# A change to a kernel

A Trainium2 kernel in raw Bass. Each change is traced through the code before it is run; then its result is given, and at the end why.

## The inputs

From the reference program:

~~~python
kernel_name = 'mk_flamingo_gated_d1_seqx_r4_825e32'
~~~

The reference program's inputs, by name, type and shape:

~~~text
x: float32 [4, 512, 512]
ctx_1024: float32 [4, 512, 256]
g_xattn: float32 [1]
g_ffn: float32 [1]
L0_xattn_Wq: float32 [128, 256]
L0_xattn_bq: float32 [128]
L0_xattn_Wk: float32 [128, 256]
L0_xattn_bk: float32 [128]
L0_ffn_W_up: float32 [2048, 512]
L0_ffn_W_gate: float32 [2048, 512]
L0_ffn_W_down: float32 [512, 2048]
~~~

## The kernel

This version passes the check below. Parts that the changes do not touch are left out, as marked.

~~~python
from contextlib import ExitStack
import concourse.bass as bass
from concourse import mybir
def gated_block_kernel(nc, x, xT, first, ctxT, wqkT, wugT, wdT, x1_dram, out):
    F32, F16, BF16, F8 = mybir.dt.float32, mybir.dt.float16, mybir.dt.bfloat16, mybir.dt.float8e4
    ALU, ACT, AX = mybir.AluOpType, mybir.ActivationFunctionType, mybir.AxisListType
    P = 128
    NB, ROWS, DM = x.shape
    NC = ctxT.shape[2]
    KD = DM // P
    NT = ROWS // P
    NE = wdT.shape[1]
    WCOLS = NE * KD * P
    NABS = 4
    ACOLS = WCOLS // NABS
    NU = NE // 2
    NN = 2 * NU
# ... lines 18 to 28 left out
    with stack:
# ... lines 30 to 33 left out
        x_sb = sb("x_sb", [P, NB * NT * DM])
        xt_flat = sb("xt_sb", [P, NT * KD * P])
        sh = sb("sh", [P, 4 * 2048])
        w_sb = sb("w_sb", [P, 2 * WCOLS])
        xf = sb("xf", [P, NB * KD * ROWS])
        xb_hi = sb("xb_hi", [P, 7 * 1024], F16)
        xb_lo = sb("xb_lo", [P, 7 * 1024], F16)
        t3_flat = sb("t3_sb", [P, 1024])[:, :]
        t3_sb = t3_flat.rearrange("p (i n) -> p i n", i=4)
        c21 = sb("c21", [P, ROWS])
        early = sb("early", [P, 1024])[:, :]
# ... lines 45 to 66 left out
        su, kap0, kap, c0, c1, c_out = (cut(1) for _ in range(6))
# ... lines 68 to 72 left out
        h_ring = [sh[:, s * 2048:(s + 1) * 2048].bitcast(F16) for s in range(4)]
        t_d = x_sb[:, 2 * NT * DM:4 * NT * DM].bitcast(BF16)
        w_f32 = w_sb[:, :].rearrange("p (u m c) -> p u m c", u=NU, m=2)
        wbf = w_sb[:, :].bitcast(BF16).rearrange("p (u m c) -> p u m c", u=NU, m=2)
# ... lines 77 to 79 left out
        pair = [stack.enter_context(nc.psum_tensor(f"pair{j}", [P, 1024], F32)) for j in range(4)]
# ... lines 81 to 84 left out
        ps_c = (pair[0], pair[3])
# ... lines 86 to 95 left out
        d_tb = {blk: sem(f"d_tb{blk}") for blk in ("B11", "B21", "B22", "T1", "T2", "T3", "T4")}
# ... lines 97 to 107 left out
        s_inv, s_round, s_tern, s_sum = (sem(n) for n in ("s_inv", "s_round", "s_tern", "s_sum"))
        s_beld, s_td, s_dround, s_tda = (sem(n) for n in ("s_beld", "s_td", "s_dround", "s_tda"))
        s_th, s_tl = sem("s_th"), sem("s_tl")
        s_t1, s_t2, s_t3, s_t4 = (sem(n) for n in ("s_t1", "s_t2", "s_t3", "s_t4"))
        s_p = {j: sem(f"s_p{j}") for j in range(1, 8)}
# ... lines 113 to 115 left out
        s_mul = {c: sem(f"s_mul{c}") for c in ("11", "12", "21", "22")}
        s_hi = {c: sem(f"s_hi{c}") for c in ("11", "12", "21", "22")}
        s_lo = {c: sem(f"s_lo{c}") for c in ("11", "12", "21", "22")}
        SUMS = ("S1", "S2", "S3", "S4")
        s_sh = {c: sem(f"s_sh{c}") for c in SUMS}
        s_shi = {c: sem(f"s_shi{c}") for c in SUMS}
        s_slo = {c: sem(f"s_slo{c}") for c in SUMS}
        s_tw, s_fin, s_ef = sem("s_tw"), sem("s_fin"), sem("s_ef")
        s_half = sem("s_half")
        s_ss, s_ts, s_mp, s_xe = (sem(n) for n in ("s_ss", "s_ts", "s_mp", "s_xe"))
        s_dt, s_ev, s_shift = sem("s_dt"), sem("s_ev"), sem("s_shift")
        A11, A12, A21, A22, S1, S2, S4, S3 = range(8)
        T_ORDER = ("B11", "B21", "T3", "T1", "T2", "B22", "T4")
        T_ORDER_B = ("T3", "B11", "B21", "T1", "T2", "B22", "T4")
# ... lines 130 to 138 stand in the diff
                 (13, "11"): (4, 0), (13, "22"): (4, 2), (13, "S1"): (4, 4), (13, "S3"): (4, 6),
                 (13, "21"): (5, 0), (13, "S4"): (5, 2), (14, "S2"): (5, 4), (14, "S3"): (5, 6),
                 (14, "S4"): (6, 0), (15, "S2"): (6, 2), (15, "S3"): (6, 4), (15, "S4"): (6, 6)}
        OPERAND = {1: "11", 2: "21", 3: "S4", 4: "22", 5: "S1", 6: "S2", 7: "S3"}
        WEIGHT = {1: (0, 0), 2: (1, 0), 3: (1, 1), 4: "T4", 5: "T1", 6: "T2", 7: "T3"}
        TARGET = {1: (0, 0), 2: (0, 0), 3: (0, 1), 4: (1, 0), 5: (1, 1), 6: (0, 1), 7: (1, 1)}
        def t_done(n, blk):
            return T_ORDER.index(blk) + 1 if n < NU else 7 + T_ORDER_B.index(blk) + 1
        def x_tile(b, i):
            return x_sb[:, (b * NT + i) * DM:(b * NT + i + 1) * DM]
# ... lines 149 to 156 left out
        def in_tiles(block):
            return block.rearrange("p (i n) -> p i n", i=NT)
        def xb_block(lo, blk):
            return (xb_hi, xb_lo)[lo][:, T_BLK[blk] * 1024:(T_BLK[blk] + 1) * 1024]
        def d_tb_done(n, blk):
            return 32 if n < NU else 64
        def f16_half(block, h):
            return in_tiles(block.bitcast(F16)[:, h * 1024:(h + 1) * 1024])
        def stage(n, blk, lo):
# ... lines 166 to 171 left out
                return in_tiles(xb_block(lo, ("T4", "T2")[j - 1]))
            if blk == "T3":
                return in_tiles(spare(5, lo))
            home, h = {("B11", 0): (early, 0), ("B11", 1): (x_half[2, 0], 0), ("B21", 0): (early, 1), ("B21", 1): (t3_flat, 0),
# ... lines 176 to 204 left out
        def x_sum(b, k):
            home = xf[:, 6144:8192] if b == 0 else xb_hi[:, 1024:5120].bitcast(F32)
# ... lines 207 to 224 left out
        def spare(u, m):
            return w_sb[:, :].bitcast(F16).rearrange("p (u m c) -> p u m c", u=NU, m=2)[:, u, m, UC:2 * UC]
        def h_part(n, c, lo):
            o = (HSLOT[c] + 4 * lo) * 512
            return h_ring[n % 4][:, o:o + 512]
        def sum_f32(n, c):
            if n < G0:
                k = SUMS.index(c)
                return spare(k // 2, k % 2).bitcast(F32)
            return xf[:, 4096 + SUMS.index(c) * 512:4096 + (SUMS.index(c) + 1) * 512]
        def freed(n, c, lo):
# ... lines 236 to 283 stand in the diff
                return bank[t][:, 0:256]
            if j == 2:
                return bank[(6, 7, 4, 5, 6)[t]][:, 0:256 if t < NT - 1 else 128]
            return bank[4 + t // 2][:, (t % 2) * 256:(t % 2 + 1) * 256]
# ... lines 288 to 291 left out
        def fin_rows(g, j, t):
            b, c = TARGET[j]
# ... lines 294 to 299 left out
        def hold(eng, s, value):
            eng.wait_ge(s, value)
            eng.nop(nofuse=True)
        block = stack.enter_context(nc.Block())
        @block.sync
        def _(sp):
# ... lines 306 to 359 left out
            def stage_down(c):
# ... lines 361 to 364 left out
                else:
                    sp.wait_ge(s_tda, c - 1)
                sp.dma_start(xt_flat[:, :], down_cols(c)).then_inc(d_dw, 16)
            def transpose_block(n, blk):
                sp.wait_ge(s_th, t_done(n, blk))
                sp.wait_ge(s_tl, t_done(n, blk))
                if n == 0 and blk in ("T2", "T4"):
                    sp.wait_ge(d_tb[{"T2": "T1", "T4": "T2"}[blk]], 32)
                if n == 0 and blk == "T3":
                    sp.wait_ge(s_abs, 2 * NABS)
                if n == NU:
                    sp.wait_ge(s_p[P_OF[blk]], NU)
                for lo in range(2):
                    to = xb_block(lo, blk).rearrange("p (g t) -> p g t", g=8)
                    sp.dma_start_transpose(to, stage(n, blk, lo)).then_inc(d_tb[blk], 16)
# ... lines 380 to 405 left out
            for h in range(2):
                sp.wait_ge(s_ef, fin_done(2, 4, 2 * h + 1))
# ... lines 408 to 411 left out
                for b in range(2):
                    sp.wait_ge(d_half[b], 32 * (h + 1))
                    at = (b * NT + 2 * h) * DM
                    sp.dma_start(x_sb[:, at:at + 2 * DM].rearrange("p (i n) -> p i n", i=2),
                                 x1_dram[b, 2 * h:2 * h + 2].rearrange("i p n -> p i n")).then_inc(d_re[b], 16)
            for j in (7, 3, 4, 2):
                b, c = TARGET[j]
                for t in range(NT + (j == 2)):
                    lo, hi = fin_cols(1, j, t)
                    row = min(t, NT - 1) * P
                    sp.wait_ge(s_ef, fin_done(1, j, t))
# ... lines 423 to 425 left out
        def _(pool):
# ... lines 427 to 453 left out
            def rstd1_two(b, h):
# ... lines 455 to 461 left out
                pool.tensor_scalar(km1[:, g:g + 2], km1[:, g:g + 2], -1.0, 0.0, ALU.mult, ALU.add).then_inc(s_r1, 2)
# ... lines 463 to 467 left out
            def x_sum_1(b):
                for i in range(NT):
                    pool.wait_ge(*xt_in(b, i))
                pool.tensor_tensor(x_sum(b, 0), x_quarter(b, 1, 0), x_quarter(b, 1, 1), ALU.add).then_inc(s_ss, 1)
# ... lines 472 to 495 left out
            def sum_1(u):
                hold(pool, s_tern, u + 1)
                if u == 2:
                    hold(pool, s_half, 1)
                pool.tensor_tensor(a_blk(u, S1), a_blk(u, A21), a_blk(u, A22), ALU.add, saturate=False).then_inc(s_sum, 1)
            def sum_2(u):
                hold(pool, s_sum, 4 * u + 1)
                pool.tensor_tensor(a_blk(u, S2), a_blk(u, S1), a_blk(u, A11), ALU.subtract, saturate=False).then_inc(s_sum, 1)
            def sum_4(u):
                hold(pool, s_sum, 4 * u + 2)
                pool.tensor_tensor(a_blk(u, S4), a_blk(u, A12), a_blk(u, S2), ALU.subtract, saturate=False).then_inc(s_sum, 1)
            def sum_3(u):
                pool.tensor_tensor(a_blk(u, S3), a_blk(u, A11), a_blk(u, A21), ALU.subtract, saturate=False).then_inc(s_sum, 1)
# ... lines 509 to 541 left out
            for b in range(NS, NB - 1):
                for i in range(NT):
# ... lines 544 to 548 left out
                    if b == 2 and i == 0:
# ... lines 550 to 552 left out
                        pool.tensor_scalar(su[:, :], scale[:, 0:1], 1.0 / XS, 0.0, ALU.mult, ALU.add).then_inc(s_coef, 1)
# ... lines 554 to 570 left out
            pool.tensor_tensor(c_out[:, :], c1[:, :], tanh_sb[:, 1:2], ALU.mult).then_inc(s_coef, 1)
            def h_of(n, c):
                return cb(n, c)[:, 0:512]
            def low_s(n, c):
                hold(pool, s_shi[c], n - GB + 1)
                pool.tensor_tensor(part(n, c, 1), sum_f32(n, c), part(n, c, 0), ALU.subtract).then_inc(s_slo[c], 1)
            def h_sum_3(n):
                if n == G0:
                    for blk in ("B11", "B21", "T1", "T2", "B22", "T3", "T4"):
                        pool.wait_ge(d_tb[blk], d_tb_done(NU, blk))
                hold(pool, s_mul["12"], n + 1)
                if n > GB:
                    hold(pool, s_slo["S3"], n - GB)
                pool.tensor_tensor(sum_f32(n, "S3"), h_of(n, "11"), h_of(n, "12"), ALU.subtract).then_inc(s_sh["S3"], 1)
            def h_sum_1(n):
                hold(pool, s_mul["22"], n + 1)
                if n > GB:
                    hold(pool, s_slo["S1"], n - GB)
                pool.tensor_tensor(sum_f32(n, "S1"), h_of(n, "12"), h_of(n, "22"), ALU.add).then_inc(s_sh["S1"], 1)
            def h_sum_2(n):
                hold(pool, s_sh["S3"], n - GB + 1)
                if n > GB:
                    hold(pool, s_slo["S2"], n - GB)
                pool.tensor_tensor(sum_f32(n, "S2"), h_of(n, "22"), sum_f32(n, "S3"), ALU.subtract).then_inc(s_sh["S2"], 1)
            def h_sum_4(n):
                hold(pool, s_mul["21"], n + 1)
                hold(pool, s_sh["S2"], n - GB + 1)
                if n > GB:
                    hold(pool, s_slo["S4"], n - GB)
                pool.tensor_tensor(sum_f32(n, "S4"), h_of(n, "21"), sum_f32(n, "S2"), ALU.subtract).then_inc(s_sh["S4"], 1)
            def block_t2():
                hold(pool, s_tl, t_done(NU, "T1"))
                pool.tensor_tensor(xf_half(3, 0), xf_half(3, 1), xf_half(3, 0), ALU.subtract).then_inc(s_t2, 1)
# ... lines 604 to 609 stand in the diff
            sum_3(3)
            sum_1(4)
            sum_2(4)
            sum_4(4)
            sum_3(4)
            sum_1(5)
# ... lines 616 to 625 stand in the diff
            sum_4(7)
            sum_3(7)
            block_t2()
            h_sum_1(6)
            h_sum_2(6)
            block_t4()
            low_s(6, "S3")
            h_sum_4(6)
            low_s(6, "S4")
            h_sum_3(7)
            h_sum_1(7)
            h_sum_2(7)
            low_s(7, "S3")
            h_sum_4(7)
# ... lines 640 to 683 left out
        def _(pe):
# ... lines 685 to 715 left out
            def mix(b, i):
# ... lines 717 to 723 left out
                at = at_batch(b)
# ... lines 725 to 752 left out
            def total(lo, hi, count, at):
                pe.wait_ge(s_abs, count)
                pe.matmul(at[:, 0:hi - lo], ones[:, :], wabs[:, lo:hi], start=True, stop=True).then_inc(s_tot, 1)
# ... lines 756 to 820 left out
            def product(n, j, dst, a, blk, start):
                u = n % NU
                if n % NU == 0:
                    pe.wait_ge(d_tb[blk], d_tb_done(n, blk))
# ... lines 825 to 833 left out
                last.then_inc(s_p[j], 1)
            def product1(n):
                if n < NU:
# ... lines 837 to 841 left out
                elif n == 1:
                    pe.wait_ge(s_at, NG)
                    pe.wait_ge(s_red, 4)
                else:
# ... lines 846 to 855 stand in the diff
                    pe.wait_ge(s_exp, NG)
                else:
                    pe.wait_ge(s_c["11"], n)
                product(n, 2, ps_y, A12, "B21", True)
            def product5(n):
# ... lines 861 to 864 left out
                if n < NU:
                    pe.wait_ge(s_sum, 4 * n + 1)
                product(n, 5, ps_z, S1, "T1", True)
# ... lines 868 to 885 left out
            def expand(dst, units, b, i, first, last, lo_col=0, hi_col=DM):
                for n in units:
                    for r in range(2):
# ... lines 889 to 893 left out
                        else:
                            pe.wait_ge(s_tda, e // 4)
# ... lines 896 to 901 left out
            def down_tile(n, i):
                q, h = (n - 3) // 2, (n - 3) % 2
                if i < 2:
                    pe.wait_ge(s_mul["21"], n)
                else:
                    pe.wait_ge(s_ev, 4 * (n - 3) + i - 1)
                expand(ps_c[(n - 1) % 2][:, (i % 2) * 512:(i % 2 + 1) * 512], (2 * q, 2 * q + 1), h, i, True, True)
            def final(g, j, t, units, first, last):
                c, w = OPERAND[j], WEIGHT[j]
                if t == 0:
                    ready, count = hidden_ready(units[-1], c)
# ... lines 913 to 922 stand in the diff
                                        start=first and u == units[0] and lo == 0 and not (side and t % 2 == 1),
                                        stop=last and u == units[-1] and lo == 1, skip_group_check=True)
                if last:
                    ins.then_inc(s_fin, 1)
# ... lines 927 to 936 stand in the diff
            product6(0)
            product3(0)
            product7(0)
# ... lines 940 to 992 left out
            down_tile(6, 0)
            down_tile(6, 1)
            down_tile(6, 2)
            down_tile(6, 3)
            product7(6)
            product1(7)
            product2(7)
            product5(7)
# ... lines 1001 to 1010 stand in the diff
            product5(8)
# ... lines 1012 to 1073 stand in the diff
            between(0, 1, 0)
            product3(12)
            between(0, 5, 0)
            between(0, 6, 0)
# ... lines 1078 to 1127 left out
            pe.wait_ge(s_c["12"], NN)
            for t in range(NT):
                final(1, 5, t, ends, True, False)
            pe.wait_ge(s_c["11"], NN)
            pe.wait_ge(s_ef, 14 * NT)
            for t in range(NT):
                final(1, 1, t, ends + (n,), True, True)
            for t in range(NT):
                pe.wait_ge(s_ef, fin_done(1, 1, t))
# ... lines 1137 to 1141 left out
            for t in range(NT):
                pe.wait_ge(s_ef, fin_done(1, 6, t))
                final(1, 7, t, ends + (n,), False, True)
            for t in range(NT):
                pe.wait_ge(s_ef, fin_done(1, 5, t | 1))
                final(1, 3, t, ends + (n,), False, True)
            for t in range(NT):
                pe.wait_ge(s_ef, fin_done(1, 7, t))
                final(1, 4, t, ends + (n,), False, True)
            pe.wait_ge(s_mul["21"], NN)
            for t in range(NT + 1):
                if t > 1:
                    pe.wait_ge(s_ef, fin_done(1, 3, 1) if t == 2 else fin_done(1, 3, 3) if t == 3 else fin_done(1, 2, 0))
                final(1, 2, t, ends + (n,), True, True)
        @block.scalar
        def _(act):
            def sum_abs(m, c):
                act.wait_ge(d_w[m][c], 16)
                if m < 2:
                    src = w_f32[:, 2 * c:2 * c + 2, m, :]
                else:
                    src = xf[:, (2 if c == 0 else 3) * ACOLS:(3 if c == 0 else 4) * ACOLS]
# ... lines 1164 to 1206 left out
            def high_t(n, blk, src):
                before = ({"B22": "B11", "T3": "B21", "T2": "T3"} if n < NU else
                          {"B22": "B11", "T2": "B11", "T4": "B21"}).get(blk)
                if before:
                    act.wait_ge(d_tb[before], d_tb_done(n, before))
                act.activation(stage(n, blk, 0), src, ACT.Copy).then_inc(s_th, 1)
# ... lines 1213 to 1306 left out
            def silu(n, c):
                if c == "21":
                    act.wait_ge(s_p[4], n + 1)
                    if n > 0:
                        act.wait_ge(s_lo["21"], n)
                    if n > GB:
                        act.wait_ge(s_sh["S4"], n - GB)
                    src = ps_c[n % 2][:, 0:512]
                else:
                    act.wait_ge(s_c[c], n + 1)
                    src = cb(n, c)[:, 0:512]
                if n == 0:
                    act.wait_ge(s_coef, 1)
                act.activation(cb(n, c)[:, 0:512], src, ACT.Silu, scale=su[:, :]).then_inc(s_silu[c], 1)
# ... lines 1321 to 1329 stand in the diff
                before(n, c)
# ... lines 1331 to 1340 stand in the diff
                if n == 0:
                    act.wait_ge(s_tl, t_done(0, "T2"))
                    act.wait_ge(s_t4, 1)
                else:
                    act.wait_ge(s_lo["11"], n)
                if n > GB:
                    act.wait_ge(s_sh["S3"], n - GB)
                act.activation(cb(n, "11"), ps_c[n % 2][:, :], ACT.Copy).then_inc(s_cp1, 1)
            def copy_u2(n):
                act.wait_ge(s_p[6], n + 1)
                if n == 0:
                    act.wait_ge(s_tl, t_done(0, "T4"))
                else:
                    act.wait_ge(s_lo["12"], min(n, GB))
                if n > GB:
                    act.wait_ge(s_sh["S1"], n - GB)
                act.activation(cb(n, "12"), ps_c[n % 2][:, :], ACT.Copy).then_inc(s_cu2, 1)
            def copy_5(n):
                act.wait_ge(s_p[5], n + 1)
                if n == 0:
                    act.wait_ge(s_tl, t_done(0, "T1"))
                elif n == 1:
                    act.wait_ge(s_tl, t_done(0, "B22"))
                else:
                    act.wait_ge(s_lo["22"], n - 1)
                if n > GB + 1:
                    act.wait_ge(s_sh["S2"], n - GB - 1)
# ... lines 1368 to 1374 stand in the diff
                    .then_inc(s_shift, 1)
            def round_down(c):
                act.wait_ge(d_dw, 16 * (c + 1))
                act.wait_ge(s_inv, 2)
                act.activation(xt_flat[:, :], xt_flat[:, :], ACT.Identity, bias=magic, scale=inv[:, 2:3])\
                    .then_inc(s_dround, 1)
            def sign_down(c):
                act.wait_ge(s_dround, c)
                act.wait_ge(d_spill, 16 * 8)
                act.wait_ge(s_x2n, NG if c > 1 else 3 * NT)
                act.activation(t_d[:, c * ACOLS:(c + 1) * ACOLS], xt_flat[:, :], ACT.Sign, bias=nmagic).then_inc(s_tda, 1)
            def block_high(n, blk):
                if n == 0:
                    act.wait_ge(s_t4, 1)
                    act.wait_ge(s_tl, t_done(0, "T3"))
# ... lines 1390 to 1396 left out
                elif blk == "T1":
                    act.wait_ge(s_t1, 2)
                    act.wait_ge(s_tl, t_done(NU, "T3"))
# ... lines 1400 to 1403 left out
                src = {"B11": (2, 0), "B21": (2, 1), "T1": (3, 0), "T2": (3, 0), "B22": (3, 1), "T4": (2, 1)}
# ... lines 1405 to 1464 left out
            round_down(1)
            high_h(3, "22")
            high_h(4, "11")
            copy_u2(4)
# ... lines 1469 to 1477 stand in the diff
            high_h(4, "22")
            sign_unit(6)
# ... lines 1480 to 1500 stand in the diff
            sign_unit(7)
            block_high(NU, "T1")
            sign_down(2)
            copy_1(7)
# ... lines 1505 to 1510 left out
            high_s(6, "S3")
# ... lines 1512 to 1514 left out
            high_s(6, "S2")
            block_high(NU, "T2")
# ... lines 1517 to 1521 left out
            block_high(NU, "B22")
            high_s(6, "S4")
            round_down(3)
            block_high(NU, "T4")
            silu(7, "22")
            high_s(7, "S3")
            copy_1(8)
            copy_5(8)
            silu(8, "11")
            silu(7, "21")
            copy_u2(8)
            high_s(7, "S1")
            high_s(7, "S2")
            silu(8, "12")
            sign_down(3)
            high_h(7, "22")
            high_h(8, "11")
            shift(1, 0)
            high_s(7, "S4")
            high_h(7, "21")
            silu(8, "22")
            high_s(8, "S3")
            shift(1, 1)
            silu(8, "21")
            copy_5(9)
            high_s(8, "S1")
            copy_1(9)
            high_h(8, "22")
            high_h(8, "21")
            high_s(8, "S2")
            silu(9, "11")
            copy_u2(9)
            high_s(8, "S4")
# ... lines 1555 to 1659 left out
        def _(dve):
# ... lines 1661 to 1676 left out
            def make_x1(b, i):
                hold(dve, s_r1, b * NT + i + 1)
                dve.wait_ge(s_xm, (b - NS) * NT + i + 1)
                dve.scalar_tensor_tensor(x_tile(b, i), ps_x[i % 2], tr1_of(b, i), x_tile(b, i),
                                         ALU.mult, ALU.add).then_inc(s_x1, 1)
            def add_mixed(b, j):
                lh, mh = MIX_TO[j]
                hold(dve, s_r1, b * NT + 2 * lh + 2)
                for i in range(2):
# ... lines 1686 to 1689 left out
                    dve.scalar_tensor_tensor(cols, mix_bank(j)[:, i * 256:(i + 1) * 256], tr1_of(b, 2 * lh + i), cols,
                                             ALU.mult, ALU.add).then_inc(s_xe, 1)
# ... lines 1692 to 1702 left out
            def norm_x1(b, i):
# ... lines 1704 to 1707 left out
                at = b % 2 * NT + i
                dve.tensor_scalar(xn_tile(b, i), rows(x_tile(b, i)), mv2[:, at, 0:1], r2[:, at:at + 1],
                                  ALU.subtract, ALU.mult).then_inc(s_x2n, 1)
            def weight_scale(lo, hi, at, before):
                dve.wait_ge(s_tot, 1 if lo == 0 else 2)
                dve.tensor_reduce(wred[:, lo:hi], at[:, 0:(hi - lo) * NABS].rearrange("p (m c) -> p m c", m=hi - lo),
                                  AX.X, ALU.add).then_inc(s_red, 1)
# ... lines 1715 to 1719 left out
                dve.tensor_scalar(thr[:, lo:hi], scale[:, lo:hi], 0.5, None, ALU.mult).then_inc(s_red, 1)
                dve.tensor_scalar(nthr[:, lo:hi], scale[:, lo:hi], -0.5, None, ALU.mult).then_inc(s_thr, 1)
            def low_t(n, blk, src):
                hold(dve, s_th, t_done(n, blk))
                dve.tensor_tensor(stage(n, blk, 1), src, stage(n, blk, 0), ALU.subtract).then_inc(s_tl, 1)
            dve.wait_ge(s_bias, 1)
            hold(dve, s_proj0, 3)
            dve.tensor_scalar(q_sb[:, 0:P], ps_q[:, 0:P], bqk_sb[:, 0:1], None, ALU.add).then_inc(s_q0, 1)
            row_max(0, 0)
            for i in range(NT):
# ... lines 1730 to 1732 left out
                if i > 0:
                    hold(dve, s_rz, i + 1)
                    dve.tensor_scalar(p_rows(0, i), p_rows(0, i), rz[:, i:i + 1], None, ALU.mult).then_inc(s_pn0, 1)
# ... lines 1736 to 1784 left out
            for b in range(NS, NB):
                last = b == NB - 1
                for i in range(NT):
# ... lines 1788 to 1810 left out
                    if b == 2:
# ... lines 1812 to 1815 left out
                        if i == 3:
                            hold(dve, s_t1, 1)
                            hold(dve, s_tl, t_done(0, "B11"))
                            dve.tensor_tensor(xf_half(0, 0), t3_sb, xf_half(0, 0), ALU.add).then_inc(s_t2, 1)
# ... lines 1820 to 1827 left out
            def add_11(n):
                dve.wait_ge(s_p[2], n + 1)
                hold(dve, s_cp1, n + 1)
                dve.tensor_tensor(cb(n, "11"), ps_y[:, :], cb(n, "11"), ALU.add).then_inc(s_c["11"], 1)
            def add_12(n):
                dve.wait_ge(s_p[3], n + 1)
                hold(dve, s_cu2, n + 1)
                dve.tensor_tensor(cb(n, "12"), ps_z[:, :], cb(n, "12"), ALU.add).then_inc(s_c["12"], 1)
            def add_22(n):
                dve.wait_ge(s_p[7], n + 1)
                hold(dve, s_cp5, n + 1)
                dve.tensor_tensor(cb(n, "22"), ps_c[n % 2][:, :], cb(n, "22"), ALU.add).then_inc(s_c["22"], 1)
            def make_h(n, c):
                hold(dve, s_silu[c], n + 1)
                gate = ps_c[n % 2][:, 512:1024] if c == "21" else cb(n, c)[:, 512:1024]
                dve.scalar_tensor_tensor(cb(n, c)[:, 0:512], cb(n, c)[:, 0:512], kap[:, :], gate,
                                         ALU.mult, ALU.mult).then_inc(s_mul[c], 1)
            def low_h(n, c):
                hold(dve, s_hi[c], n + 1)
                dve.tensor_tensor(part(n, c, 1), shaped(n, c, cb(n, c)[:, 0:512]), part(n, c, 0), ALU.subtract)\
                    .then_inc(s_lo[c], 1)
            def low_s(n, c):
                hold(dve, s_shi[c], n - GB + 1)
                dve.tensor_tensor(part(n, c, 1), shaped(n, c, sum_f32(n, c)), part(n, c, 0), ALU.subtract)\
                    .then_inc(s_slo[c], 1)
            def ternary_below(e):
# ... lines 1854 to 1860 left out
                dve.tensor_scalar(t_tmp, xt_flat[:, e * DM:(e + 1) * DM], nthr[:, 2:3], None, ALU.is_lt).then_inc(s_beld, 1)
            def ternary_above(e):
                hold(dve, s_beld, e + 1)
                dve.scalar_tensor_tensor(t_d[:, e * DM:(e + 1) * DM], xt_flat[:, e * DM:(e + 1) * DM], thr[:, 2:3], t_tmp,
                                         ALU.is_gt, ALU.subtract).then_inc(s_td, 1)
            def evict(k, at, b, i):
# ... lines 1867 to 1874 stand in the diff
                q, h = (n - 3) // 2, (n - 3) % 2
                evict(4 * (n - 3) + i, ps_c[(n - 1) % 2][:, (i % 2) * 512:(i % 2 + 1) * 512], h, i)
            def final_evict(g, j, t):
# ... lines 1878 to 1906 stand in the diff
            def weights_t2(g):
                hold(dve, s_tw, 4 * (1, 2, 0)[g] + 2)
                dve.tensor_tensor(down_t(g, "T2"), down_td(g, 1, 1), down_t(g, "T1"), ALU.subtract).then_inc(s_tw, 1)
            def weights_t4(g):
                hold(dve, s_tw, 4 * (1, 2, 0)[g] + 3)
                dve.tensor_tensor(down_t(g, "T4"), down_td(g, 1, 0), down_t(g, "T2"), ALU.subtract).then_inc(s_tw, 1)
# ... lines 1913 to 1915 left out
            def block_t3():
                hold(dve, s_x2n, NG)
                dve.wait_ge(d_tb["T4"], d_tb_done(0, "T4"))
                dve.tensor_tensor(t3_sb, xf_half(3, 1), xf_half(3, 0), ALU.subtract).then_inc(s_t3, 1)
            def block_low(blk):
                if blk in ("B11", "T2"):
                    hold(dve, *{"B11": (s_t1, 2), "T2": (s_t4, 2)}[blk])
                src = {"B11": (2, 0), "B21": (2, 1), "T1": (3, 0), "T2": (3, 0), "B22": (3, 1), "T4": (2, 1)}
# ... lines 1924 to 1997 left out
            evict_half(4, 0)
            low_h(3, "12")
            low_h(4, "11")
            evict_half(4, 1)
            add_12(4)
            evict_half(4, 2)
            make_h(4, "12")
            evict_half(4, 3)
            low_h(3, "22")
# ... lines 2007 to 2013 stand in the diff
            block_low("T3")
            evict_half(5, 0)
            make_h(5, "11")
            evict_half(5, 1)
            low_h(4, "22")
            add_12(5)
            evict_half(5, 2)
            evict_half(5, 3)
            low_h(5, "11")
# ... lines 2023 to 2037 stand in the diff
            block_low("B21")
            evict_half(6, 2)
            evict_half(6, 3)
            low_h(6, "11")
            block_low("T1")
            add_22(6)
            add_11(7)
            make_h(6, "22")
# ... lines 2046 to 2058 stand in the diff
            low_h(7, "11")
            low_s(6, "S1")
            low_s(6, "S2")
            make_h(7, "22")
            add_11(8)
# ... lines 2064 to 2124 stand in the diff
            add_11(11)
            weights_t2(0)
# ... lines 2127 to 2139 stand in the diff
            low_s(11, "S1")
            final_evict(0, 1, 0)
            low_s(11, "S2")
            final_evict(0, 5, 0)
            final_evict(0, 6, 0)
            make_h(12, "11")
            add_22(12)
# ... lines 2147 to 2257 left out
def kernel(x, ctx_1024, g_xattn, g_ffn, L0_xattn_Wq, L0_xattn_bq, L0_xattn_Wk, L0_xattn_bk,
# ... lines 2259 to 2262 left out
    P = 128
    f = np.ascontiguousarray
    x, ctx = np.asarray(x), np.asarray(ctx_1024)
    NB, T, D = x.shape
# ... lines 2267 to 2292 left out
~~~

## The check

Each version is built for the chip and then run in the instruction-level simulator with its race detector on. The run must end, and the outputs must be finite and agree with the reference within bounds. A version can fail by a data race, a semaphore race, a deadlock, NaN or inf, wrong values, a read of memory that it has not written, or a refusal by the build. The simulator fills memory that was never written with NaN and refuses most reads of bytes that still belong to an earlier tile.

## Change 1, to the kernel above

~~~diff
--- before.py
+++ after.py
@@ -130,9 +130,9 @@
         P_OF = {"B11": 1, "B21": 2, "T1": 5, "T2": 6, "B22": 3, "T3": 7, "T4": 4}
         T_BLK = {"B11": 0, "B21": 1, "B22": 2, "T1": 3, "T2": 4, "T3": 5, "T4": 6}
         HSLOT = {"11": 0, "12": 1, "21": 2, "22": 3}
-        GB, G0, G1 = NU - 2, NU, NU + 4
+        GB, G0, G1 = NU - 4, NU, NU + 4
         PART = (1, 5, 6, 3, 7, 2, 4)
-        FIN = [(2, j, t) for h in range(2) for j in PART for t in (2 * h, 2 * h + 1)]
+        FIN = [(2, j, t) for t in range(NT) for j in PART]
         FIN += [(0, j, t) for t in range(NT) for j in PART] + [(1, j, t) for j in (1, 6, 5, 7, 3, 4, 2) for t in range(NT + (j == 2))]
         PLACE = {(12, "11"): (2, 0), (12, "21"): (2, 2), (12, "22"): (2, 4), (12, "S1"): (2, 6),
                  (12, "S2"): (3, 0), (12, "S3"): (3, 2), (12, "S4"): (3, 4), (13, "S2"): (3, 6),
@@ -236,48 +236,48 @@
             u, k = PLACE[n, c]
             m, o = (k + lo) // 4, (k + lo) % 4 * 512
             return wbf[:, u, m, o:o + 512].bitcast(F16)
+        S_HOME = {(4, "S2"): (2, 0), (4, "S3"): (2, 1), (4, "S4"): (3, 0), (5, "S2"): (3, 1), (5, "S3"): (4, 0), (5, "S4"): (4, 1),
+                  (6, "S2"): (6, 0), (6, "S3"): (6, 1), (6, "S4"): (7, 0), (7, "S3"): (7, 1), (7, "S2"): (5, 0), (7, "S4"): (5, 1)}
+        def strided(n, c):
+            return G0 <= n < G1 and c in ("11", "21", "22", "S1")
         def part(n, c, lo):
             slot = "12" if c == "S1" else c
-            if n >= NN - 2 and slot in HSLOT:
-                o = (HSLOT[slot] + 4 * lo) * 512 + (n - NN + 2) * P
+            if strided(n, c):
+                o = (HSLOT[slot] + 4 * lo) * 512 + (n - G0) * P
                 return sh[:, :].bitcast(F16).rearrange("p (i s) -> p i s", i=NT)[:, :, o:o + P]
+            if slot in HSLOT and n >= NN - 2:
+                o = (HSLOT[slot] + 4 * lo) * 512
+                return h_ring[n - NN + 2][:, o:o + 512]
             if n >= G1:
                 return freed(n, c, lo)
             if slot in HSLOT:
                 return h_part(n, slot, lo)
             if n < G0:
-                k = (n - GB) * 3 + SUMS.index(c) - 1
-                return spare(2 + k // 2, k % 2)[:, lo * 512:(lo + 1) * 512]
+                return spare(*S_HOME[n, c])[:, lo * 512:(lo + 1) * 512]
             k = ((n - G0) * 3 + SUMS.index(c) - 1) * 2 + lo
-            for home, size in ((xt_flat, 8), (xf[:, 6144:8192], 8), (t3_flat, 4), (early, 4)):
+            for home, size in ((xf[:, 6144:8192], 8), (t3_flat, 4), (early, 4), (w_sb[:, 2048:4096], 8)):
                 if k < size:
                     return home[:, k * 256:(k + 1) * 256].bitcast(F16)
                 k -= size
         def shaped(n, c, src):
-            return in_tiles(src) if n >= NN - 2 and c in ("11", "21", "22", "S1") else src
+            return in_tiles(src) if strided(n, c) else src
         def hidden(n, c, lo, t):
             at = part(n, c, lo)
-            return at[:, t] if n >= NN - 2 and c in ("11", "21", "22", "S1") else at[:, t * P:(t + 1) * P]
+            return at[:, t] if strided(n, c) else at[:, t * P:(t + 1) * P]
         def hidden_ready(n, c):
             return (s_lo[c], n + 1) if c in HSLOT else (s_slo[c], n - GB + 1)
         def down_td(g, r, c):
-            if g == 2:
-                return down_td(1, r, c)[:, 2:4]
+            g = 1 if g == 2 else g
             view = t_d[:, g * 8 * DM:(g + 1) * 8 * DM].rearrange("p (u r c n) -> p u r c n", u=4, r=2, c=2)
             return view[:, :, r, c, :]
         def down_t(g, blk):
-            if g == 2:
-                k = ("T1", "T2", "T3", "T4").index(blk)
-                return spare(6, k // 2).bitcast(BF16)[:, k % 2 * 512:(k % 2 + 1) * 512].rearrange("p (u n) -> p u n", u=2)
-            m, k = {"T1": (0, 0), "T2": (0, 1), "T3": (1, 0), "T4": (1, 1)}[blk]
-            return wbf[:, g, m, k * 1024:(k + 1) * 1024].rearrange("p (u n) -> p u n", u=4)
+            home = wbf[:, 0, :, :].rearrange("p m c -> p (m c)") if g == 0 else xt_flat.bitcast(BF16)
+            k = ("T1", "T2", "T3", "T4").index(blk)
+            return home[:, k * 1024:(k + 1) * 1024].rearrange("p (u n) -> p u n", u=4)
         def fin_done(g, j, t):
             return FIN.index((g, j, t)) + 1
         def fin_bank(g, j, t):
-            if g == 2:
-                o = (0 if j in (1, 6, 7, 4) else 512) + t % 2 * 256
-                return ps_c[t // 2][:, o:o + 256]
-            if g == 0:
+            if g != 1:
                 o = 0 if j in (1, 6, 7, 4) else 512
                 return ps_c[(t + 1) % 2][:, o:o + 256]
             if j in (1, 6, 7, 4):
@@ -604,6 +604,10 @@
             def block_t4():
                 hold(pool, s_t2, 2)
                 pool.tensor_tensor(xf_half(2, 1), xf_half(2, 1), xf_half(3, 0), ALU.subtract).then_inc(s_t4, 1)
+            sum_1(0)
+            sum_2(0)
+            sum_4(0)
+            sum_3(0)
             sum_1(3)
             sum_2(3)
             sum_4(3)
@@ -616,10 +620,22 @@
             sum_2(5)
             sum_4(5)
             sum_3(5)
+            h_sum_3(4)
+            h_sum_1(4)
+            h_sum_2(4)
+            low_s(4, "S3")
             sum_1(6)
             sum_2(6)
             sum_4(6)
             sum_3(6)
+            h_sum_4(4)
+            low_s(4, "S4")
+            h_sum_3(5)
+            h_sum_1(5)
+            h_sum_2(5)
+            low_s(5, "S3")
+            h_sum_4(5)
+            low_s(5, "S4")
             h_sum_3(6)
             sum_1(7)
             sum_2(7)
@@ -846,10 +862,8 @@
                     pe.wait_ge(s_mul["21"], n - 1)
                 if n >= 4:
                     pe.wait_ge(s_ev, 4 * min(n - 3, GB))
-                if n in (10, 11):
-                    pe.wait_ge(s_ef, 14 * (n - 9))
-                if n > G1:
-                    pe.wait_ge(s_ef, 7 * (NT + n - G1))
+                if n > G0:
+                    pe.wait_ge(s_ef, 7 * (n - G0))
                 product(n, 1, ps_c[n % 2], A11, "B11", True)
             def product2(n):
                 if n == 0:
@@ -913,10 +927,10 @@
                     pe.wait_ge(ready, count)
                     if j >= 4:
                         pe.wait_ge(s_tw, 4 * (2, 3, 1)[g])
-                side = g == 2 or j in (5, 3) and g == 1
+                side = g == 1 and j in (5, 3)
                 at, end = fin_cols(g, j, t)
                 for u in units:
-                    k = u - GB if g == 2 else (u - G0) % 4
+                    k = u % 4
                     cols = down_t(g, w)[:, k, :] if j >= 4 else down_td(g, *w)[:, k, at:end]
                     for lo in range(2):
                         ins = pe.matmul(fin_bank(g, j, t), hidden(u, c, lo, min(t, NT - 1)), cols,
@@ -927,10 +941,11 @@
             group = tuple(range(G0, G1))
             def between(g, j, t):
                 if j in (1, 5):
-                    pe.wait_ge(s_mul["21"], G0 + 1 + t // 2 if g == 2 else G1 + t)
+                    pe.wait_ge(s_mul["21"], (G0 if g == 2 else G1) + t)
                 else:
-                    pe.wait_ge(s_ef, fin_done(g, {6: 1, 7: 6, 4: 7, 3: 5, 2: 3}[j], t | 1 if g == 2 else t))
-                final(g, j, t, (GB, GB + 1) if g == 2 else (G0, G0 + 1, G0 + 2, G0 + 3), j in (1, 5, 2), True)
+                    pe.wait_ge(s_ef, fin_done(g, {6: 1, 7: 6, 4: 7, 3: 5, 2: 3}[j], t))
+                at = GB if g == 2 else G0
+                final(g, j, t, (at, at + 1, at + 2, at + 3), j in (1, 5, 2), True)
             product1(0)
             product2(0)
             product5(0)
@@ -1001,10 +1016,6 @@
             product4(6)
             product6(7)
             product3(7)
-            down_tile(7, 0)
-            down_tile(7, 1)
-            down_tile(7, 2)
-            down_tile(7, 3)
             product7(7)
             product1(8)
             product2(8)
@@ -1012,62 +1023,58 @@
             product4(7)
             product6(8)
             product3(8)
-            down_tile(8, 0)
-            down_tile(8, 1)
-            down_tile(8, 2)
-            down_tile(8, 3)
+            between(2, 1, 0)
+            between(2, 5, 0)
+            between(2, 6, 0)
+            between(2, 3, 0)
+            between(2, 7, 0)
+            between(2, 2, 0)
+            between(2, 4, 0)
             product7(8)
             product2(9)
             product4(8)
             product5(9)
             product1(9)
-            between(2, 1, 0)
             between(2, 1, 1)
-            between(2, 5, 0)
             between(2, 5, 1)
             product6(9)
             product3(9)
-            between(2, 6, 0)
             between(2, 6, 1)
-            between(2, 3, 0)
             between(2, 3, 1)
             product7(9)
-            between(2, 7, 0)
             between(2, 7, 1)
-            between(2, 2, 0)
             between(2, 2, 1)
             product4(9)
-            between(2, 4, 0)
             between(2, 4, 1)
             product2(10)
             product5(10)
             product1(10)
             between(2, 1, 2)
-            between(2, 1, 3)
             between(2, 5, 2)
-            between(2, 5, 3)
             product6(10)
             product3(10)
             between(2, 6, 2)
-            between(2, 6, 3)
             between(2, 3, 2)
-            between(2, 3, 3)
             product7(10)
             between(2, 7, 2)
-            between(2, 7, 3)
             between(2, 2, 2)
-            between(2, 2, 3)
             product4(10)
             between(2, 4, 2)
-            between(2, 4, 3)
             product2(11)
             product1(11)
             product5(11)
+            between(2, 1, 3)
+            between(2, 5, 3)
             product6(11)
             product3(11)
+            between(2, 6, 3)
+            between(2, 3, 3)
             product7(11)
+            between(2, 7, 3)
+            between(2, 2, 3)
             product2(12)
             product4(11)
+            between(2, 4, 3)
             product1(12)
             product5(12)
             product6(12)
@@ -1321,9 +1328,11 @@
             def before(n, c):
                 if n >= NN - 2:
                     act.wait_ge(s_fin, 7 * (NT + n - NN + 3))
-                elif n in (10, 11):
-                    act.wait_ge(s_fin, fin_done(2, {"11": 1, "21": 2, "22": 4, "12": 5}[c], NT - 1))
-                elif 4 <= n < G1:
+                elif n >= G1:
+                    act.wait_ge(s_fin, 7 * NT)
+                elif n >= G0:
+                    act.wait_ge(s_fin, fin_done(2, {"11": 1, "21": 2, "22": 4, "12": 5}[c], n - G0))
+                elif n >= 4:
                     act.wait_ge(s_dt, 4 * d_half_done(n, c))
             def high_h(n, c):
                 act.wait_ge(s_mul[c], n + 1)
@@ -1331,10 +1340,12 @@
                 act.activation(part(n, c, 0), shaped(n, c, cb(n, c)[:, 0:512]), ACT.Copy).then_inc(s_hi[c], 1)
             def high_s(n, c):
                 act.wait_ge(s_sh[c], n - GB + 1)
-                if n == G0:
-                    act.wait_ge(s_tda, 3)
                 if c == "S1":
                     before(n, "12")
+                elif n == NU - 1 and c != "S3":
+                    act.wait_ge(d_tb["T3"], d_tb_done(NU, "T3"))
+                elif n >= G1:
+                    act.wait_ge(s_fin, 7 * NT)
                 act.activation(part(n, c, 0), shaped(n, c, sum_f32(n, c)), ACT.Copy).then_inc(s_shi[c], 1)
             def copy_1(n):
                 act.wait_ge(s_p[1], n + 1)
@@ -1368,7 +1379,7 @@
                 act.activation(cb(n, "22"), ps_z[:, :], ACT.Copy).then_inc(s_cp5, 1)
             def shift(b, i):
                 if b < 2:
-                    act.wait_ge(s_ev, 4 * (2, 5)[b] + i + 1)
+                    act.wait_ge(s_ev, 4 * (2, 3)[b] + i + 1)
                 else:
                     act.wait_ge(d_re[b - 2], 16 * (i // 2 + 1))
                 act.activation(y_tile(b, i), y_tile(b, i), ACT.Identity, bias=km1[:, b * NT + i:b * NT + i + 1])\
@@ -1469,9 +1480,9 @@
             silu(4, "12")
             sign_down(1)
             silu(4, "22")
+            high_s(4, "S3")
             copy_1(5)
             copy_5(5)
-            high_h(4, "12")
             block_high(NU, "T3")
             silu(4, "21")
             round_part(6, 1)
@@ -1480,21 +1491,27 @@
             silu(5, "11")
             copy_u2(5)
             high_h(4, "21")
+            high_s(4, "S1")
+            high_s(4, "S2")
+            high_s(4, "S4")
             high_h(5, "11")
             block_high(NU, "B11")
             silu(5, "12")
             round_down(2)
             round_part(7, 0)
             silu(5, "22")
+            high_s(5, "S3")
             copy_1(6)
             high_h(5, "22")
             silu(6, "11")
-            high_h(5, "12")
             copy_5(6)
             block_high(NU, "B21")
             silu(5, "21")
             copy_u2(6)
             high_h(5, "21")
+            high_s(5, "S1")
+            high_s(5, "S2")
+            high_s(5, "S4")
             high_h(6, "11")
             silu(6, "12")
             round_part(7, 1)
@@ -1867,8 +1884,6 @@
                 dve.wait_ge(s_dt, k + 1)
                 if k == 0:
                     hold(dve, s_coef, 2)
-                if 16 <= k < 20:
-                    hold(dve, s_shift, k - 16 + 1)
                 dve.scalar_tensor_tensor(y_tile(b, i), at, c_out[:, :], y_tile(b, i), ALU.mult, ALU.add)\
                     .then_inc(s_ev, 1)
             def evict_half(n, i):
@@ -1878,29 +1893,20 @@
                 dve.wait_ge(s_fin, fin_done(g, j, t | 1 if g == 1 and j in (5, 3) else t))
                 if g == 0 and j in (1, 5):
                     hold(dve, s_shift, 2 * NT + 2 * t + TARGET[j][0] + 1)
+                elif g == 2 and j in (1, 5):
+                    hold(dve, s_shift, TARGET[j][0] * NT + t + 1)
                 elif j in (2, 3, 7):
                     hold(dve, s_ef, fin_done(g, {2: 1, 3: 6, 7: 5}[j], min(t, NT - 1)))
                 dve.scalar_tensor_tensor(fin_rows(g, j, t), fin_bank(g, j, t), c_out[:, :], fin_rows(g, j, t),
                                          ALU.mult, ALU.add).then_inc(s_ef, 1)
-            def final_evict_two(j, t):
-                dve.wait_ge(s_fin, fin_done(2, j, t + 1))
-                if j == 5:
-                    hold(dve, s_shift, NT + t + 2)
-                elif j in (2, 3, 7):
-                    hold(dve, s_ef, fin_done(2, {2: 1, 3: 6, 7: 5}[j], t + 1))
-                b, c = TARGET[j]
-                o = (b * NT + t) * DM
-                both = x_sb[:, o:o + 2 * DM].rearrange("p (i n) -> p i n", i=2)[:, :, c * 256:(c + 1) * 256]
-                o = 0 if j in (1, 6, 7, 4) else 512
-                at = ps_c[t // 2][:, o:o + 512].rearrange("p (i n) -> p i n", i=2)
-                dve.scalar_tensor_tensor(both, at, c_out[:, :], both, ALU.mult, ALU.add).then_inc(s_ef, 2)
             def weights_t1(g):
                 if g == 2:
                     hold(dve, s_tda, 3)
+                elif g == 0:
+                    hold(dve, s_p[4], G0 + 1)
+                    hold(dve, s_slo["S4"], NU - GB)
                 else:
-                    hold(dve, s_p[4], G0 + 1 + g)
-                if g == 0:
-                    hold(dve, s_slo["S4"], 2)
+                    hold(dve, s_fin, 7 * NT)
                 dve.tensor_tensor(down_t(g, "T1"), down_td(g, 0, 1), down_td(g, 0, 0), ALU.subtract).then_inc(s_tw, 1)
             def weights_t3(g):
                 dve.tensor_tensor(down_t(g, "T3"), down_td(g, 1, 1), down_td(g, 0, 1), ALU.subtract).then_inc(s_tw, 1)
@@ -2007,7 +2013,6 @@
             add_22(4)
             make_h(4, "22")
             block_t3()
-            low_h(4, "12")
             block_t1()
             make_h(4, "21")
             add_11(5)
@@ -2023,15 +2028,18 @@
             make_h(5, "12")
             add_22(5)
             low_h(4, "21")
+            low_s(4, "S1")
+            low_s(4, "S2")
             make_h(5, "22")
             add_11(6)
-            low_h(5, "12")
             low_h(5, "22")
             block_low("B11")
             make_h(5, "21")
             make_h(6, "11")
             add_12(6)
             low_h(5, "21")
+            low_s(5, "S1")
+            low_s(5, "S2")
             evict_half(6, 0)
             make_h(6, "12")
             evict_half(6, 1)
@@ -2046,13 +2054,9 @@
             make_h(6, "21")
             make_h(7, "11")
             low_h(6, "22")
-            evict_half(7, 0)
             add_12(7)
-            evict_half(7, 1)
             block_low("T2")
-            evict_half(7, 2)
             make_h(7, "12")
-            evict_half(7, 3)
             low_h(6, "21")
             block_low("B22")
             add_22(7)
@@ -2064,61 +2068,64 @@
             block_low("T4")
             make_h(7, "21")
             make_h(8, "11")
+            weights_t1(2)
+            weights_t3(2)
+            weights_t2(2)
+            weights_t4(2)
             add_12(8)
-            evict_half(8, 0)
-            evict_half(8, 1)
+            final_evict(2, 1, 0)
+            final_evict(2, 5, 0)
+            final_evict(2, 6, 0)
+            final_evict(2, 3, 0)
+            final_evict(2, 7, 0)
+            final_evict(2, 2, 0)
+            final_evict(2, 4, 0)
             make_h(8, "12")
             low_s(7, "S1")
-            evict_half(8, 2)
-            weights_t1(2)
             low_h(8, "11")
-            evict_half(8, 3)
             add_22(8)
             low_h(7, "21")
-            weights_t3(2)
             low_s(7, "S2")
-            weights_t2(2)
             low_h(7, "22")
-            weights_t4(2)
             make_h(8, "22")
             make_h(8, "21")
             add_11(9)
-            final_evict_two(1, 0)
-            final_evict_two(5, 0)
             low_s(8, "S1")
             make_h(9, "11")
+            final_evict(2, 1, 1)
+            final_evict(2, 5, 1)
             add_12(9)
-            final_evict_two(6, 0)
-            final_evict_two(3, 0)
+            final_evict(2, 6, 1)
+            final_evict(2, 3, 1)
             make_h(9, "12")
             add_22(9)
+            final_evict(2, 7, 1)
+            final_evict(2, 2, 1)
             low_s(8, "S2")
-            final_evict_two(7, 0)
             low_h(8, "22")
             make_h(9, "22")
+            final_evict(2, 4, 1)
             low_h(8, "21")
-            final_evict_two(2, 0)
             make_h(9, "21")
-            final_evict_two(4, 0)
             low_h(9, "11")
             low_h(9, "22")
             low_s(9, "S1")
             add_11(10)
             low_s(9, "S2")
-            final_evict_two(1, 2)
             make_h(10, "11")
-            final_evict_two(5, 2)
+            final_evict(2, 1, 2)
+            final_evict(2, 5, 2)
             add_12(10)
-            final_evict_two(6, 2)
-            final_evict_two(3, 2)
+            final_evict(2, 6, 2)
+            final_evict(2, 3, 2)
             make_h(10, "12")
             add_22(10)
+            final_evict(2, 7, 2)
+            final_evict(2, 2, 2)
             low_h(9, "21")
-            final_evict_two(7, 2)
             low_h(10, "11")
             make_h(10, "22")
-            final_evict_two(2, 2)
-            final_evict_two(4, 2)
+            final_evict(2, 4, 2)
             make_h(10, "21")
             weights_t1(0)
             weights_t3(0)
@@ -2127,13 +2134,20 @@
             make_h(11, "11")
             low_h(10, "22")
             low_s(10, "S1")
+            final_evict(2, 1, 3)
+            final_evict(2, 5, 3)
             add_12(11)
+            final_evict(2, 6, 3)
+            final_evict(2, 3, 3)
             add_22(11)
+            final_evict(2, 7, 3)
+            final_evict(2, 2, 3)
             make_h(11, "12")
             low_h(10, "21")
             weights_t4(0)
             low_h(11, "11")
             make_h(11, "22")
+            final_evict(2, 4, 3)
             low_s(10, "S2")
             make_h(11, "21")
             add_11(12)
~~~

### Trace

1. The hunks, in order.
   - Constants: `GB` goes from `NU - 2` to `NU - 4`, and `FIN` for group 2 becomes tile-major.
   - Homes: `S_HOME`, `strided`, `part`, `shaped`, `hidden`, `down_td`, `down_t` and `fin_bank` get new homes in `w_sb`, `sh`, `xf`, `xt_flat` and the `ps_c` banks.
   - Pool: calls for `sum_1(0)`, `sum_2(0)`, `sum_4(0)`, `sum_3(0)` are added, as are the h-sums and low parts for units 4 and 5. These touch `a_blk(0, ...)`, `s_sum`, `s_sh` and `s_slo`.
   - PE: `product1` waits change. `final` and `between` now use four units. `down_tile(7, .)` and `down_tile(8, .)` go, and the group 2 order is new.
   - ACT: `before`, `high_s` and `shift` waits change. `high_h(4, "12")` and `high_h(5, "12")` go, and `high_s` for units 4 and 5 is added.
   - DVE: the `s_shift` hold in `evict` goes and `final_evict` gains one for g=2. `weights_t1` waits change. `evict_half(7, .)` and `evict_half(8, .)` go, and `final_evict(2, ...)` replaces the paired form.

2. Sizes. The (12..15, c) entries of `PLACE`, `G1 = NU + 4` and `NN = 2 * NU` fit NU = 8. Then G0 = 8, G1 = 12, NN = 16, and `GB` is 4 where it was 6. Group 2 is units 4..7. `FIN` has 28 entries for group 2, followed by 28 for group 0.

3. `s_ev` and the eviction counts. Down tiles remain for n = 3..6, with k = 4*(n-3)+i from 0 to 15, so `s_ev` ends at 16. `product1` waits `4 * min(n - 3, GB)`: 4 at n=4, 16 at n=7, 16 at n=15. `shift(1, i)` waits 4*3+i+1 = 13..16. All are reachable, and `shift(1, 3)` meets exactly 16.

4. Is the removed `s_shift` hold in `evict` missed? It served k = 16..19, which no longer occur. The group 2 evictions for j = 1, 5 hold `TARGET[j][0] * NT + t + 1`. TARGET[1] is (0,0), so the count is t+1; TARGET[5] is (1,1), so it is 5+t. `shift(0, .)` comes before `shift(1, .)`, so these counts name the right tiles. This closes.

5. `s_hi["12"]` and `s_lo["12"]`. With `high_h` and `low_h` for units 4 and 5 "12" removed, `s_lo["12"]` stops at 4. `copy_u2(n)` asks `min(n, GB)` = 4 at most, and for n > 4 it adds `s_sh["S1"]` at n - 4. `h_sum_1(4)` gives the first. The counts are consistent.

6. `S_HOME`. (7, "S2") and (7, "S4") use `spare(5, 0)` and `spare(5, 1)`, the home of `stage(n, "T3", lo)`. Is the transpose still reading it? `high_s` for n == NU-1 and c != "S3" waits `d_tb["T3"]` at 64, the completion of both transposes of the second round. (6, .) and (7, "S3") lie in units 6 and 7. On ACT `sign_unit(6)` and `sign_unit(7)` precede `high_s(6, "S3")`. The bodies of the ternary steps are left out, so that part rests on queue order and the sum waits.

7. Bank reuse by group 2. `fin_bank(2, j, t)` is `ps_c[(t + 1) % 2]`, so t=0 uses pair[3]. `between(2, 1, 0)` waits `s_mul["21"]` ≥ 8, that is `make_h(7, "21")`, the last reader of `ps_c[7 % 2]`. `product1(9)` returns to that bank after `s_ef` ≥ 7, the seven evictions of t=0. `product1(10)` waits 14, `product1(11)` 21 and `product1(12)` 28. DVE issues them in that order. This closes.

8. New Pool waits between units 4 and 5. `low_s(4, "S3")` needs `high_s(4, "S3")`, which ACT issues after `silu(4, "22")`. `sum_1(6)` needs `s_tern` 7; ACT issues `sign_unit(6)` before `silu(5, "21")`, whose wait is `s_sh["S4"]` ≥ 1. `high_s(4, "S4")` needs `h_sum_4(4)`, which Pool reaches after the sums of unit 6. No cycle appears in the printed order.

9. The four added calls for unit 0. `sum_2(u)` contains `hold(pool, s_sum, 4 * u + 1)`, and `sum_4(u)` holds `4 * u + 2`. Before the change the printed tail began with `sum_1(3)` and then `sum_2(3)`, which holds 13. `sum_1(3)` adds only one. So twelve increments of `s_sum` must already have come before it in the passing kernel, or Pool would stop there for ever. Units 0, 1 and 2 have four sums each, which makes twelve. `sum_1` even has a branch for `u == 2`, so calls for small units exist in lines left out (509 to 570 include unprinted Pool code).

10. Could the earlier calls have covered only units 1 and 2, with this hunk supplying unit 0? Then `s_sum` would stand at 8 when `sum_1(3)` ran and at 9 when `sum_2(3)` held 13: the passing kernel would deadlock. The count therefore includes unit 0. `product5(0)` also waits `s_sum` ≥ 1 and reads `a_blk(0, S1)`, so somebody wrote it earlier. The diff removes no such call and left-out lines are untouched. The four additions repeat the sums of unit 0.

11. Consequence for memory. The repeated `sum_1(0)` executes `pool.tensor_tensor(a_blk(u, S1), ...)` after `hold(pool, s_tern, 1)`, already met. PE reads that block in `product(n, 5, ps_z, S1, "T1", True)` for n = 0, which needs `s_sum` ≥ 1 and its transposes. Nothing added makes Pool wait on `s_p[6]`, `s_p[3]` or `s_p[7]`, and no earlier hold of Pool covers them, so the repeated writes of S2, S4 and S3 and the PE reads of products 6, 3 and 7 are unordered. The values are equal, but the accesses conflict.

12. Consequence inside Pool. The repeated `sum_2(0)` holds `s_sum` ≥ 1, which was met long ago, so its read of `a_blk(0, S1)` is not held back by the new write's completion. The Trainium skill's GPSIMD page says successive Pool instructions are no barrier between the Q7 cores; here each core reads its own partitions, so this pair is weaker evidence than the PE read.

13. Consequence for counts. After the repeat `s_sum` stands at 16 before unit 3 begins. `product5(3)` waits 4*3+1 = 13, reached by the repeated `sum_1(0)`. PE may then read `a_blk(3, S1)` while Pool's `sum_1(3)` has not written it. `sum_2(3)` holding 13 passes too, without waiting for `sum_1(3)`. Every later unit is off by four: `product5(4)` waits 17, which the first sum of unit 3 meets. Each is a read of S blocks unordered with their writer.

14. Which class comes first? All printed increments of `s_sum` come from Pool in program order, so the fault is less two rival incrementers than a stale count that lets accesses through. The detector would meet two conflicting accesses to `w_sb` with no ordering: PE product reads against Pool sum writes. Wrong values or NaN could follow from `product5(3)`, but the race does not depend on the schedule. A remaining doubt is an unprinted line whose range depends on `GB`, which could change the earlier calls; nothing printed shows one.

15. Forecast. The retimed banks, shift counts and eviction counts hold up. The repeated unit 0 sums rewrite operands that PE reads without order and move `s_sum` four ahead for all units from 3. A data race is expected first, with a semaphore race or wrong values as lesser alternatives.

Verdict before the run: it fails with a data race (chance of passing: 13 in 100).

### Result

The version failed with a data race.

~~~text
RaceCondition: Single-core race (core 0)
READ(w_sb) without proper synchronization with prior op WRITE(w_sb) which is Pool instruction #125, but this READ is only synchronized with Pool instructions through #123.
Prior Instruction I-588 :  PL TensorTensor out=[dt.float8e4@w_sb_set+1024:[[65536, 128], [4096, 2], [1, 256]]] in=[dt.float8e4@w_sb_set+512:[[65536, 128], [4096, 2], [1, 256]], dt.float8e4@w_sb_set+768:[[65536, 128], [4096, 2], [1, 256]]] op=AluOpType.add  update:S[s_sum]++1
Current Instruction I-591 :  PL TensorTensor out=[dt.float8e4@w_sb_set+1280:[[65536, 128], [4096, 2], [1, 256]]] in=[dt.float8e4@w_sb_set+1024:[[65536, 128], [4096, 2], [1, 256]], dt.float8e4@w_sb_set:[[65536, 128], [4096, 2], [1, 256]]] op=AluOpType.subtract  update:S[s_sum]++1
~~~

## Trying a fix

Steps 10 to 12 found it: I-588 is the repeated `sum_1(0)`, I-591 the repeated `sum_2(0)`, whose old hold covers Pool only through #123, not #125. Drop the repeats. Also mend tile 0: `weights_t1(2)` and `final_evict(2, 5, 0)` precede `add_12(8)` and `low_s(7, "S1")`, which they need.

~~~diff
--- before.py
+++ after.py
@@ -605,8 +605,4 @@
                 hold(pool, s_t2, 2)
                 pool.tensor_tensor(xf_half(2, 1), xf_half(2, 1), xf_half(3, 0), ALU.subtract).then_inc(s_t4, 1)
-            sum_1(0)
-            sum_2(0)
-            sum_4(0)
-            sum_3(0)
             sum_1(3)
             sum_2(3)
@@ -1024,5 +1020,10 @@
             product6(8)
             product3(8)
+            pe.wait_ge(s_tda, 3)
             between(2, 1, 0)
+            product7(8)
+            product2(9)
+            product4(8)
+            product5(9)
             between(2, 5, 0)
             between(2, 6, 0)
@@ -1031,8 +1032,4 @@
             between(2, 2, 0)
             between(2, 4, 0)
-            product7(8)
-            product2(9)
-            product4(8)
-            product5(9)
             product1(9)
             between(2, 1, 1)
@@ -2069,9 +2066,18 @@
             make_h(7, "21")
             make_h(8, "11")
+            add_12(8)
+            make_h(8, "12")
+            low_s(7, "S1")
+            low_h(8, "11")
+            add_22(8)
+            low_h(7, "21")
+            low_s(7, "S2")
+            low_h(7, "22")
             weights_t1(2)
             weights_t3(2)
             weights_t2(2)
             weights_t4(2)
-            add_12(8)
+            make_h(8, "22")
+            make_h(8, "21")
             final_evict(2, 1, 0)
             final_evict(2, 5, 0)
@@ -2081,13 +2087,4 @@
             final_evict(2, 2, 0)
             final_evict(2, 4, 0)
-            make_h(8, "12")
-            low_s(7, "S1")
-            low_h(8, "11")
-            add_22(8)
-            low_h(7, "21")
-            low_s(7, "S2")
-            low_h(7, "22")
-            make_h(8, "22")
-            make_h(8, "21")
             add_11(9)
             low_s(8, "S1")
~~~

Without the repeats `s_sum` is 12 before `sum_1(3)`, as the holds expect. `sign_down(3)` can now follow `silu(8, "12")`, and the unit 7 low parts precede the tile 0 evictions. PE waits for `s_tda` 3 before reading `t_d`; `between(2, 1, 0)` stays early because `high_h(8, "11")` needs its count. The tile still ends before `product1(9)`. Calls and waits in left-out lines, chiefly on Pool and ACT, could still close a cycle or leave a race. Chance of passing: 55 in 100.

The patched version passed the check.

The pass confirms the count without the repeats and a working order for tile 0; no hunk was tested alone, and the patched version was not run on a chip. It cures the fault. The try ascribes #123 to the hold of `sum_2(0)`, but that hold asks only for `s_sum` ≥ 1, which is the first of the twelve earlier sums; the message does not say which wait gives #123. It gives up part of the change's placement: the tile 0 products after `between(2, 1, 0)` now follow `product5(9)` instead of preceding `product7(8)`. The wait on `s_tda` orders the read of `t_d` after `sign_down(3)`. No other printed place needs mending.

## Why change 1 failed

The deciding rule comes from the code: a hold on `s_sum` at 4*u+1 orders `sum_2(u)` behind `sum_1(u)` only while exactly 4*u increments precede that unit. Before the change this was so for unit 3, and each hold named the sum just written.

The printed order shows a second fault: a call in an in-order queue may not wait for something that another queue supplies only after a later call of the first. DVE held `s_tda` ≥ 3 before `add_12(8)`, while ACT reached `sign_down(3)` only behind `silu(8, "12")`, which waits for that add. The pass fits this reading, but no run showed the deadlock.

On a chip the harm is plain: `product5(3)` waits 13, which the repeated `sum_1(0)` can supply before unit 3's S1 is written, so PE may read stale weights.

The trace in hindsight. The verdict was right. Steps 9 and 10 decided it: twelve earlier increments make the added calls repeats.

Step 12 found the reported pair but ranked it too low, as "weaker evidence than the PE read"; the message names just that Pool write and Pool read. Step 14's "The detector would meet two conflicting accesses to `w_sb` with no ordering: PE product reads against Pool sum writes" is false for this run: both accesses are Pool's.

Step 15's "The retimed banks, shift counts and eviction counts hold up" misses the order of the calls. Besides the `s_tda` cycle, `final(2, 5, 0)` waits `s_slo["S1"]` ≥ 4, while DVE has `low_s(7, "S1")` behind `final_evict(2, 5, 0)`. Step 7 checked the banks and not this order. Also, `between(2, 1, 0)` waited for `s_mul["21"]` ≥ 8 and `s_lo["11"]` ≥ 8, and neither follows `sign_down(3)`, which writes `t_d`. The race was reported first, and the patched version's DVE and PE hunks mend these places.

Steps 6 and 9 rested partly on left-out lines; step 14's doubt about unprinted earlier calls is settled, since the patched version passes without the four.

The PE race of steps 11 and 13 was not shown on its own; the patched version lacks its cause.

To carry over. When a change adds calls that increment a cumulative semaphore, recount what already precedes them from the absolute values in the next holds: a repeated increment lets each later hold pass before the write it was meant to cover.
